# A change to a kernel

A Trainium2 kernel in raw Bass. Each change is traced through the code before it is run; then its result is given, and at the end why.

## The kernel

This version passes the check below. Parts that the changes do not touch are left out, as marked.

~~~python
from contextlib import ExitStack
import concourse.bass as bass
from concourse import mybir
F32 = mybir.dt.float32
BF16 = mybir.dt.bfloat16
U32 = mybir.dt.uint32
I32 = mybir.dt.int32
ALU = mybir.AluOpType
ACT = mybir.ActivationFunctionType
AX = mybir.AxisListType.X
P = 128
B, SEQ, D = 8, 256, 256
TILES = B * SEQ // P
SPARE = 4
KC = D // P
CTX = 77
H, HD, PAD = 16, 16, 32
HC = H // 4
VW = HD + 1
MEM, SH, SD_ = 64, 4, 64
SVW = SD_ + 1
# ... lines 22 to 29 left out
PACKS = {
# ... lines 31 to 35 left out
                ("ff2", FF // P * D)],
    "L1_xattn": [(w + n, c) for n in "12" for w, c in (("wq", KC * H * PAD), ("wk", KC * H * PAD),
# ... lines 38 to 44 stand in the diff
    "L3_ffn": [("cn1", KC * D), ("cn2", KC * 128), ("cn3", 64), ("cn4", 1), ("gc1", KC * 128), ("gc2", 64),
               ("gc3", 1)],
}
ROWS = {
    "L0_attn": [("v1", SH * SVW), ("b1", HID), ("b2", D)],
    "L0_xattn": [("bv", H * VW), ("bo", D)],
    "L0_ffn": [("rb", E_ROUTED)],
# ... lines 52 to 70 stand in the diff
def Bag(**things):
    return type("Bag", (), things)
def places(fields):
    at, out = 0, {}
# ... lines 75 to 80 left out
class SignalPool:
# ... lines 82 to 88 left out
    def lanes(self, name, n):
        sems = self.sems.setdefault(name, [])
        while len(sems) < n:
            sems.append(self.ctx.enter_context(self.nc.semaphore(f"{name}_{len(sems)}")))
        self.raised.setdefault(name, [0, 0])
        return sems
class Signals:
    def __init__(self, pool, stage, trips, lanes, ahead=(), **per):
        self.stage, self.trips, self.lanes, self.per = stage, trips, lanes, per
        at = {n: pool.called(stage, n) for n in per}
        self.sems = {n: pool.lanes(at[n], lanes) for n in per}
        self.before = [(sem, value) for n in ("done", "zT") if n in pool.sems
                       for sem, value in zip(pool.sems[n], pool.raised[n]) if value]
        self.base = {n: list(pool.raised[at[n]]) for n in per}
        for n, k in per.items():
            for lane in range(lanes):
                pool.raised[at[n]][lane] += trips * k + (n in ahead)
        self.ends = [pool.raised["done"][lane] for lane in (0, 1)]
    def up(self, name, lane=0):
        return self.sems[name][lane], 1
    def at(self, name, lane, trip, n):
        k = self.per[name]
        assert n <= k, (self.stage, name, n, k)
        return self.sems[name][lane], trip * k + (self.base[name][lane] + n)
class Chain:
    def __init__(self, eng, sig, lane, trip):
        self.eng, self.sig, self.lane, self.trip, self.n = eng, sig, lane, trip, 0
    def link(self, ins):
        self.n += 1
        ins.then_inc(*self.sig.up("dve_step", self.lane))
        self.eng.wait_ge(*self.sig.at("dve_step", self.lane, self.trip, self.n))
# ... lines 120 to 124 left out
class Carve:
    def __init__(self, tensor, size):
        self.tensor, self.size, self.at = tensor, size, 0
    def take(self, *shape, dt=None):
        n = 1
        for s in shape:
            n *= s
        words = n if dt is None else (n + 1) // 2
        ap = self.tensor[:, self.at:self.at + words]
        self.at += words
        assert self.at <= self.size, (self.at, self.size)
        if dt is not None:
            ap = ap.bitcast(dt)
        if len(shape) == 2:
            ap = ap.rearrange("p (a b) -> p a b", a=shape[0])
        if len(shape) == 3:
            ap = ap.rearrange("p (a b c) -> p a b c", a=shape[0], b=shape[1])
        return ap
def enter(k, eng, sig):
    for sem, value in sig.before:
        eng.wait_ge(sem, value)
    sem, value = k.loaded[sig.stage]
    if value:
        eng.wait_ge(sem, value)
def hold(k, eng, name):
    eng.sem_inc(k.held[name], 1)
# ... lines 151 to 156 left out
def w_of(k, stage, name, rows=None):
    at, n = k.pack[stage][name]
    ap = k.slot[stage][:, at:at + n]
    return ap if rows is None else ap.rearrange("p (r n) -> p r n", r=rows)
def row_of(k, stage, name):
    at, n = k.rows[stage][name]
    return k.rowslot[stage][0:1, at:at + n]
def spread_of(k, stage, name):
    at, n = k.spread[stage][name]
    return k.slot[stage][:, at:at + n]
def col_of(k, name, c=0, parts=P):
    at, _ = k.colpos[name]
    return k.cols[0:parts, at + c:at + c + 1]
def scalar_of(k, name, parts=P):
# ... lines 171 to 173 left out
    at, n = k.maskpos[name]
    return k.masks[:, at:at + n]
RSQRT_STEPS = 10
# ... lines 177 to 180 left out
    for _ in range(3):
# ... lines 182 to 184 left out
def layernorm(k, ch, src, dst, st):
    v = k.nc.vector
    for t in (0, 1):
        ins = v.bn_stats(st[:, 6 * t:6 * t + 6], src[:, t, :])
# ... lines 189 to 191 left out
        ins = v.bn_aggr(st[:, 12 + 2 * t:14 + 2 * t], st[:, 6 * t:6 * t + 6])
# ... lines 193 to 195 left out
    for t in (0, 1):
        ins = v.tensor_scalar(dst[:, t, :], src[:, t, :], st[:, 12 + 2 * t:13 + 2 * t], st[:, 18 + t:19 + t],
# ... lines 198 to 207 stand in the diff
    hold(k, dve, "vector")
    for t in (0, 1):
        k.nc.vector.bn_stats(k.stats[:, bass.ds((tile + t) * 6, 6)], k.xs[:, bass.ds(tile + t, 1), :].squeeze(1))
def norms_vector(k, dve, s):
    v = k.nc.vector
    ch = Chain(dve, s.sig, 0, 0)
    hold(k, dve, "vector")
# ... lines 215 to 221 stand in the diff
    ch.link(ins)
    ch.link(v.tensor_scalar(k.var, k.norm[:, 0:TILES, 1:2].rearrange("p t o -> p (t o)"), LN_EPS, None, ALU.add))
    rsqrt(k, ch.link, k.rstd[:, 0:TILES], k.var, k.newton)
    ch.close()
def ln_apply(k, trip, lane, lanes, dst):
    x, tiles = x_of(k, trip, lane, lanes), bass.ts(trip * lanes + lane, 2)
    norm, rstd = k.norm[:, tiles, :], k.rstd[:, tiles]
    for t in (0, 1):
        ins = k.nc.vector.tensor_scalar(dst[:, t, :], x[:, t, :], norm[:, t, 0:1], rstd[:, t:t + 1], ALU.subtract,
                                        ALU.mult)
# ... lines 232 to 241 left out
def later_z_vector(k, dve, sig, bufs, trip):
    for lane, buf in enumerate(bufs):
        dve.wait_ge(*sig.at("zT_ps", lane, trip, 1))
# ... lines 245 to 252 left out
def products(k, out, pairs, row=None, start=True):
    n = len(pairs) + (row is not None)
    for i, (lhsT, rhs) in enumerate(pairs):
        ins = k.nc.tensor.matmul(out, lhsT, rhs, start=start and i == 0, stop=i == n - 1)
    if row is not None:
        ins = k.nc.tensor.matmul(out, k.ones[0:1, 0:out.shape[0]], row, start=False, stop=True)
    return ins
def proj_feature(k, out, w, src, cols, n):
    return products(k, out, [(w[:, c, cols:cols + n], src[:, c, :]) for c in range(KC)])
def proj_token(k, out, src, t, w, row=None, kc=KC):
    return products(k, out, [(src[:, c, t:t + P], w[:, c, :]) for c in range(kc)], row)
# ... lines 264 to 266 left out
    return Bag(p=p, rounds=SELF if kind == "self" else CROSS, causal=kind == "self", width=width,
               ones=width < PAD, vw=width + (width < PAD), nk=P if kind == "self" else CTX, scale=scale, topk=topk)
# ... lines 269 to 277 left out
    buf.qT = c.take(HC, SEQ)
    buf.kT = c.take(HC, 4 * (SEQ if a.causal else CTX))
# ... lines 280 to 282 left out
    buf.raw = c.take(HC, P)
    buf.o = c.take(2, H * a.width)
    if a.width == HD:
        buf.oT = buf.raw.rearrange("p c q -> p (c q)").rearrange("p (c q) -> p c q", c=H * HD // P)
    else:
        buf.oT = c.take(H * a.width // P, SEQ)
    buf.m, buf.rec, buf.sums = c.take(H), c.take(H), c.take(H)
    if a.topk:
        buf.left = c.take(4, 512)
        buf.top = c.take(H, 4 * 8)
def place(a, r, c, i):
    chunks, nkb = a.rounds[r][1:]
    return (c, i) if nkb == 1 else (2 * (c - chunks[0]) + i // 2, i % 2 * nkb)
def scores_tensor(k, pe, sig, lane, trip, a, buf, r, banks_):
    t, chunks, nkb = a.rounds[r]
# ... lines 298 to 303 left out
    for b in banks_:
# ... lines 305 to 309 left out
        keys = cut(buf.kT[:, c, :], head=4)[:, h0:h0 + n, 0:nkb * a.nk]
# ... lines 311 to 314 left out
        ins = k.nc.tensor.matmul(out, buf.qT[:, c, t * P:(t + 1) * P], keys, start=not a.causal, stop=True,
                                 skip_group_check=a.causal)
    return ins
def half_views(k, lane, a, buf, r, lo):
    t, chunks, nkb = a.rounds[r]
# ... lines 320 to 324 left out
    s_ps, s_sb, at = half_views(k, lane, a, buf, r, lo)
# ... lines 326 to 329 left out
    left, top = half_views(k, lane, a, Bag(s=buf.left), r, lo)[1], buf.top[:, at, :]
# ... lines 331 to 345 left out
    s_ps, s_sb, at = half_views(k, lane, a, buf, r, lo)
# ... lines 347 to 353 left out
    s_ps, left, _ = half_views(k, lane, a, Bag(s=buf.left), r, lo)
# ... lines 355 to 359 left out
    s_ps, s_sb, at = half_views(k, lane, a, buf, r, lo)
# ... lines 361 to 365 left out
        ins = k.nc.scalar.activation(s_sb[:, h, :], s_ps[:, h, :], ACT.Exp, scale=a.scale, bias=m)
    ins.then_inc(*sig.up("prob", lane))
def probs_scalar(k, act, sig, lane, trip, a, buf, r, half, lo):
    _, s_sb, _ = half_views(k, lane, a, buf, r, lo)
    act.wait_ge(*sig.at(a.p + "s_sb", lane, trip, 2 * r + half + 1))
    k.nc.scalar.activation(s_sb, s_sb, ACT.Exp, scale=a.scale).then_inc(*sig.up(a.p + "prob", lane))
# ... lines 372 to 377 left out
    t, chunks, nkb = a.rounds[r]
# ... lines 379 to 394 left out
    t, chunks, nkb = a.rounds[r]
# ... lines 396 to 405 left out
    t, chunks, nkb = a.rounds[r]
# ... lines 407 to 420 left out
    t, chunks, nkb = a.rounds[r]
    at, n = chunks[0], len(chunks)
# ... lines 423 to 428 left out
        ins = k.nc.tensor.transpose(bank(k, lane, 1)[:, c * P:(c + 1) * P], buf.raw[:, c, :], k.ident[:, :])
# ... lines 430 to 432 left out
    t, chunks, nkb = a.rounds[r]
    at, n = 4 * chunks[0], 4 * len(chunks)
    e = a.width
    rec = buf.rec[:, 0:n]
# ... lines 437 to 447 left out
def attention_tensor(k, pe, sig, trip, a, bufs, after_first=None):
    for lane, r, before, other, turned in attention_units(a):
# ... lines 450 to 455 left out
            scores_tensor(k, pe, sig, lane, trip, a, buf, r, (2, 3)).then_inc(*sig.up(a.p + "s_ps", lane))
# ... lines 457 to 463 left out
            scores_tensor(k, pe, sig, lane, trip, a, buf, r, (1,)).then_inc(*sig.up(a.p + "s_ps", lane))
def attention_scalar(k, act, sig, trip, a, bufs, after_first=None):
    for lane, r, before, other, turned in attention_units(a):
# ... lines 467 to 482 left out
def attention_vector(k, dve, sig, trip, chains, a, bufs, after_first=None, lane_done=None):
    for lane, r, before, other, turned in attention_units(a):
        ch, buf = chains[lane], bufs[lane]
# ... lines 486 to 516 left out
def out_tensor(k, pe, sig, lane, trip, a, buf, w, row, kc=KC):
    pe.wait_ge(*sig.at(a.p + "oT", lane, trip, 1))
    for t in (0, 1):
        ins = proj_token(k, bank(k, lane, 0)[:, t * D:(t + 1) * D], buf.oT, t * P, w, row, kc)
    ins.then_inc(*sig.up("out_ps", lane))
def residual_vector(k, dve, sig, lane, trip, i=0):
# ... lines 523 to 527 left out
def zT_tensor(k, pe, sig, trip, bufs, at=1):
    for lane, buf in enumerate(bufs):
        pe.wait_ge(*sig.at("z", lane, trip, 1))
        transpose_z_tensor(k, pe, sig, lane, trip, buf.z, bank(k, lane, at)).then_inc(*sig.up("zT_ps", lane))
def zT_scalar(k, act, sig, trip, bufs, at=1):
# ... lines 533 to 539 left out
    for _ in range(lanes):
        bufs.append(Bag(z=c.take(2, D), zT=c.take(KC, SEQ), st=c.take(22)))
    return c, bufs
def cross_qkv_tensor(k, pe, sig, lane, trip, a, buf, stage, n=""):
# ... lines 544 to 547 left out
    wq, wk, wv = (w_of(k, stage, w + n, KC) for w in ("wq", "wk", "wv"))
# ... lines 549 to 557 left out
        ins = k.nc.scalar.activation(buf.qT[:, c, :], bank(k, lane, c // 2)[:, c % 2 * SEQ:(c % 2 + 1) * SEQ],
                                     ACT.Identity, bias=col_of(k, bq, c))
# ... lines 560 to 563 left out
    at, _ = k.colpos[bk]
# ... lines 565 to 568 left out
    v.tensor_copy(buf.v[0:CTX, 0, :], bank(k, lane, 3)[0:CTX, 0:H * VW]).then_inc(*sig.up(a.p + "kv", lane))
def keys_vector(k, dve, sig, bufs):
    for buf in bufs:
        ins = k.nc.vector.memset(buf.kT, 0.0)
# ... lines 573 to 578 left out
def xattn_plan(k, stage, topk):
    a = attention("cross", topk=topk)
    c, bufs = lane_buffers(k)
    for buf in bufs:
        buf.ctxT = c.take(KC, CTX)
        attention_buffers(c, a, buf)
    more = {"kept": 2} if topk else {}
    norms = norms_plan(k, stage)
    sig = Signals(k.signals, stage, B // 2, 2, AHEAD, z=1, zT_ps=1, zT=1, ctx=1, qkv_ps=1, q=1, kv=1, oT_ps=1, oT=1,
                  out_ps=1, done=1, dve_step=k.steps[stage], **attention_signals(a), **more)
    return Bag(norms=norms, a=a, bufs=bufs, sig=sig, stage=stage)
def xattn_tensor(k, pe, s):
    enter(k, pe, s.sig)
    zT_tensor(k, pe, s.sig, 0, s.bufs)
    with pe.Fori(0, s.sig.trips) as trip:
        cross_qkv_tensor(k, pe, s.sig, 0, trip, s.a, s.bufs[0], s.stage)
        second = lambda: cross_qkv_tensor(k, pe, s.sig, 1, trip, s.a, s.bufs[1], s.stage)
        if not s.a.topk:
            second()
        attention_tensor(k, pe, s.sig, trip, s.a, s.bufs, second if s.a.topk else None)
        for lane, buf in enumerate(s.bufs):
            oT_tensor(k, pe, s.sig, lane, trip, s.a, buf)
        zT_tensor(k, pe, s.sig, trip + 1, s.bufs)
        for lane, buf in enumerate(s.bufs):
            out_tensor(k, pe, s.sig, lane, trip, s.a, buf, w_of(k, s.stage, "wo", KC), row_of(k, s.stage, "bo"))
def xattn_scalar(k, act, s):
    enter(k, act, s.sig)
    zT_scalar(k, act, s.sig, 0, s.bufs)
    with act.Fori(0, s.sig.trips) as trip:
        q_scalar(k, act, s.sig, 0, trip, s.a, s.bufs[0], s.stage + "_bq")
        second = lambda: q_scalar(k, act, s.sig, 1, trip, s.a, s.bufs[1], s.stage + "_bq")
        if not s.a.topk:
            second()
        attention_scalar(k, act, s.sig, trip, s.a, s.bufs, second if s.a.topk else None)
        for lane, buf in enumerate(s.bufs):
            oT_scalar(k, act, s.sig, lane, trip, s.a, buf)
        zT_scalar(k, act, s.sig, trip + 1, s.bufs)
def xattn_vector(k, dve, s):
    enter(k, dve, s.sig)
    norms_vector(k, dve, s.norms)
    first_z_vector(k, s.sig, s.bufs)
    keys_vector(k, dve, s.norms.keys, s.bufs)
    with dve.Fori(0, s.sig.trips) as trip:
        chains = [Chain(dve, s.sig, lane, trip) for lane in (0, 1)]
        for lane in (0, 1):
            stats_vector(k, dve, s.sig, lane, trip)
        cross_kv_vector(k, dve, s.sig, 0, trip, s.a, s.bufs[0], s.stage + "_bk")
        second = lambda: cross_kv_vector(k, dve, s.sig, 1, trip, s.a, s.bufs[1], s.stage + "_bk")
        if not s.a.topk:
            second()
        attention_vector(k, dve, s.sig, trip, chains, s.a, s.bufs, second if s.a.topk else None)
        later_z_vector(k, dve, s.sig, s.bufs, trip)
        for lane, buf in enumerate(s.bufs):
            residual_vector(k, dve, s.sig, lane, trip)
        for ch in chains:
            ch.close()
def xattn_gpsimd(k, pool, s):
    enter(k, pool, s.sig)
    with pool.Fori(0, s.sig.trips) as trip:
        for lane, buf in enumerate(s.bufs):
            context_gpsimd(k, pool, s.sig, lane, trip, buf)
# ... lines 640 to 1613 left out
GROUPS = NH1 // 4
# ... lines 1615 to 1719 left out
def L2_attn_scalar(k, act, s):
    sig, a = s.sig, k.nc.scalar.activation
    enter(k, act, sig)
    with act.Fori(0, sig.trips) as trip:
        for lane, buf in enumerate(s.bufs):
            act.wait_ge(*sig.at("zT_ps", lane, trip, 1))
            a(buf.zT.rearrange("p c t -> p (c t)"), k.ps[:, 3 * lane, :], ACT.Copy).then_inc(*sig.up("zT", lane))
        for lane, buf in enumerate(s.bufs):
            for g in range(GROUPS):
                act.wait_ge(*sig.at("s_ps", lane, trip, g + 1))
# ... lines 1730 to 1733 left out
                a(s.prob[:, g % 2], k.ps[:, 3 * (g % 2):3 * (g % 2) + 3, :], ACT.Exp, scale=NH1 ** -0.5)\
                    .then_inc(*sig.up("prob", lane))
# ... lines 1736 to 1742 left out
def L2_attn_vector(k, dve, s):
# ... lines 1744 to 1750 left out
    with dve.Fori(0, sig.trips) as trip:
# ... lines 1752 to 1756 left out
        for lane, buf in enumerate(s.bufs):
# ... lines 1758 to 1761 left out
            v.tensor_copy(buf.v1[:, :, :, 0:1],
                          k.ps[:, 3 * lane + 1, 0:2 * NH1].rearrange("p (t h o) -> p t h o", t=2, o=1))\
                .then_inc(*sig.up("kv", lane))
# ... lines 1765 to 1769 left out
            split_vector(k, ch.link, qkm, buf.rest[0:NH1], buf.parts[0:NH1]).then_inc(*sig.up("parts", lane))
        for lane, buf in enumerate(s.bufs):
            for pair in range(GROUPS // 2):
# ... lines 1773 to 1775 left out
                v.tensor_copy(buf.raw[:, 2 * pair:2 * pair + 2, :].rearrange("p g t -> p (g t)"),
                              k.ps[:, 6 + pair % 2, :]).then_inc(*sig.up("raw", lane))
        for lane, buf in enumerate(s.bufs):
            ch = chains[lane]
            out, sums, rec = (buf.oT[0:NH1, i, :] for i in range(3))
            dve.wait_ge(*s.moved.at("heads", lane, trip, 2 * 4 * 16))
            ch.link(v.reciprocal(rec, sums))
            v.tensor_tensor(out, out, rec, ALU.mult).then_inc(*sig.up("oT", lane))
        for lane, buf in enumerate(s.bufs):
            ch = chains[lane]
            x = x_of(k, trip, lane)
            dve.wait_ge(*sig.at("out_ps", lane, trip, 1))
            v.tensor_tensor(x, x, k.ps[:, lane, :].rearrange("p (t d) -> p t d", t=2), ALU.add)\
                .then_inc(*sig.up("done", lane))
# ... lines 1790 to 1795 stand in the diff
    buf.seT, buf.norm, buf.slots = c.take(KC, SLOTS), c.take(3 * SC), w_of(k, "L2_ffn", "slots", SC)
    buf.ex = c.take(SC, SEQ)
# ... lines 1798 to 1803 left out
    norms = norms_plan(k, "L2_ffn")
# ... lines 1805 to 1841 left out
def combined_tensor(k, pe, s, e):
# ... lines 1843 to 1847 left out
    ins.then_inc(*s.sig.up("out_ps"))
def slot_zT_tensor(k, pe, s, f, first):
# ... lines 1850 to 1853 left out
    transpose_z_tensor(k, pe, s.sig, 0, f, s.buf.zn, k.ps[:, 0, :]).then_inc(*s.sig.up("zT_ps"))
# ... lines 1855 to 2289 left out
def L3_ffn_scalar(k, act, s):
    sig, a = s.sig, k.nc.scalar.activation
    enter(k, act, sig)
    with act.Fori(0, sig.trips) as trip:
        def net(i):
            for lane, buf in enumerate(s.bufs):
# ... lines 2296 to 2301 left out
                elif i == 2:
                    ins = a(buf.g2b[0:64, :], g[0:64, 8:9].broadcast_to([64, P]), ACT.Gelu,
                            bias=col_of(k, "L3_ffn_gb2", 0, 64))
# ... lines 2305 to 2308 left out
        for i in range(CYCLES):
            for lane, buf in enumerate(s.bufs):
                act.wait_ge(*sig.at("oT_ps", lane, trip, i + 1))
                a(buf.zT.rearrange("p c t -> p (c t)"), bank(k, lane, 0), ACT.Copy).then_inc(*sig.up("oT", lane))
            if i == 0:
                net(1)
            for lane, buf in enumerate(s.bufs):
                act.wait_ge(*sig.at("hid_ps", lane, trip, 3 * i + 1))
                for c in range(KC):
                    ins = a(buf.h1[:, c, :], bank(k, lane, 1)[:, c * SEQ:(c + 1) * SEQ], ACT.Gelu,
                            bias=col_of(k, "L3_ffn_cb1", c))
# ... lines 2320 to 2372 left out
def store_sync(k, sp, s, out):
    with sp.Fori(0, s.sig.trips) as trip:
        for lane in (0, 1):
            sp.wait_ge(*s.sig.at("done", lane, trip, 1))
            sp.dma_start(out[bass.ts(trip * 2 + lane, 2), :, :].rearrange("t p d -> p t d"), x_of(k, trip, lane))\
                .then_inc(s.sig.sems["stored"][lane], 16)
# ... lines 2379 to 2385 stand in the diff
    with ctx:
        sb = lambda name, shape, dt=F32: ctx.enter_context(nc.sbuf_tensor(name, shape, dt))
        k = Bag(nc=nc, pack={}, rows={}, spread={}, slot={}, rowslot={}, loaded={}, steps=STEPS)
        sizes = {}
        for st in STAGES:
            k.pack[st], n = places(PACKS[st])
            _, m = places(ROWS[st])
# ... lines 2393 to 2407 left out
        k.norm, k.stats = sb("norm", [P, TILES + SPARE, 2]), sb("stats", [P, (SPARE + TILES) * 6])
        k.rstd = sb("rstd", [P, TILES + SPARE])[:, :]
# ... lines 2410 to 2415 stand in the diff
        k.cols = sb("cols", [P, n])
        k.scalars = sb("scalars", [P, len(SCALARS)])
# ... lines 2418 to 2427 left out
        sem = lambda name: ctx.enter_context(nc.semaphore(name))
# ... lines 2429 to 2441 left out
        s["L0_ffn"] = experts_plan(k)
        s["L1_attn"] = block_plan(k)
# ... lines 2444 to 2456 stand in the diff
        block = ctx.enter_context(nc.Block())
        @block.sync
        def _(sp):
            def load(st):
                i = STAGES.index(st)
                if i >= 2:
                    sig = last[STAGES[i - 2]]
                    for lane in range(2):
                        sp.wait_ge(sig.sems["done"][lane], sig.ends[lane])
                n, m, _ = sizes[st]
                sem, _ = k.loaded[st]
                if n:
                    sp.dma_start(k.slot[st][:, 0:n], a["w_" + st][:, :]).then_inc(sem, 16)
                if m:
# ... lines 2471 to 2477 stand in the diff
            sp.dma_start(buf0.zT_all[:, :, B * SEQ:B * SEQ + MEM], a["memT"].rearrange("(c p) t -> p c t", p=P))\
                .then_inc(k.mem_loaded, 16)
            sp.dma_start(buf0.z_all[0:MEM, TILES * D:(TILES + 1) * D], a["mem"][:, :]).then_inc(k.mem_loaded, 16)
            for tile, name in constants:
                dst = tile[:, :, :] if name == "ctxT" else tile[:, :]
                src = a[name].rearrange("(c p) t -> p c t", p=P) if name == "ctxT" else a[name][:, :]
                sp.dma_start(dst, src).then_inc(const_loaded, 16)
            sp.dma_start(k.earlier, a["earlier"].broadcast_to([P, 64])).then_inc(const_loaded, 16)
            sp.dma_start(k.scalars[:, :], a["scalars"].broadcast_to([P, len(SCALARS)])).then_inc(const_loaded, 16)
            sp.dma_start(k.fp8_bias, a["fp8_bias"].unsqueeze(0).broadcast_to([P, D])).then_inc(const_loaded, 16)
# ... lines 2488 to 2494 left out
        def _(pool):
            pool.wait_ge(const_loaded, n_const)
# ... lines 2497 to 2503 stand in the diff
            pe.wait_ge(const_loaded, n_const)
            L0_attn_tensor(k, pe, s["L0_attn"])
            xattn_tensor(k, pe, s["L0_xattn"])
            L0_ffn_tensor(k, pe, s["L0_ffn"])
            L1_attn_tensor(k, pe, s["L1_attn"])
# ... lines 2509 to 2515 stand in the diff
            L3_ffn_tensor(k, pe, s["L3_ffn"])
        @block.scalar
        def _(act):
# ... lines 2519 to 2521 left out
            L0_ffn_scalar(k, act, s["L0_ffn"])
            L1_attn_scalar(k, act, s["L1_attn"])
# ... lines 2524 to 2530 stand in the diff
            L3_ffn_scalar(k, act, s["L3_ffn"])
        @block.vector
        def _(dve):
            L0_attn_vector(k, dve, s["L0_attn"], x_loaded, const_loaded, n_const)
            xattn_vector(k, dve, s["L0_xattn"])
            L0_ffn_vector(k, dve, s["L0_ffn"])
            L1_attn_vector(k, dve, s["L1_attn"])
# ... lines 2538 to 2544 stand in the diff
            L3_ffn_vector(k, dve, s["L3_ffn"])
ARENA = 27300
def layouts(i):
# ... lines 2548 to 2550 left out
    def chunks(w):
        n = w.shape[0] // P
        return w.reshape(n, P, -1).transpose(1, 0, 2).reshape(P, -1)
    def padded(w):
# ... lines 2555 to 2560 stand in the diff
        return out.reshape(w.shape[0], heads * (e + 1))
    def with_ones(b, heads, e):
        out = np.ones((heads, e + 1), f32)
        out[:, 0:e] = b.reshape(heads, e)
        return out.reshape(-1)
# ... lines 2566 to 2572 left out
    def put(st, **w):
        parts = [w[n] for n, _ in PACKS[st]]
        for (n, c), p in zip(PACKS[st], parts):
            assert p.shape == (P, c), (st, n, p.shape, c)
        if parts:
            a["w_" + st] = np.ascontiguousarray(np.concatenate(parts, 1), f32)
    def put_rows(st, **r):
        parts = [r[n].reshape(-1) for n, _ in ROWS[st]]
        for (n, c), p in zip(ROWS[st], parts):
            assert p.shape == (c,), (st, n, p.shape, c)
        a["r_" + st] = np.ascontiguousarray(np.concatenate(parts)[None], f32)
    st = "L0_attn"
    put(st, wq=chunks(g(st, "wq").T), wk=chunks(g(st, "wk").T), wv=chunks(widened(g(st, "wv").T, SH, SD_)),
# ... lines 2586 to 2595 stand in the diff
    put_rows(st, rb=g(st, "router_b"))
    st = "L1_attn"
    put(st, wq=chunks(padded(heads(g(st, "q_proj")))), wk=chunks(padded(heads(g(st, "k_proj")))),
        wv=chunks(widened(heads(g(st, "v_proj")), H, HD)), ff1=chunks(g(st, "ff1_w")), ff2=chunks(g(st, "ff2_w")))
# ... lines 2600 to 2617 left out
    wf, wv = np.zeros((H, HD, H, 2, HD), f32), np.zeros((H, HD, H, HD), f32)
# ... lines 2619 to 2621 left out
    put_rows(st, bf=np.tile(fb, 2 * H), bv=np.tile(fb, H), fcb=g(st, "fc_b"))
# ... lines 2623 to 2625 left out
    col = lambda b: b.reshape(-1, P).T
    pad_col = lambda b: col(padded(b.reshape(1, D)).reshape(-1))
    c = {"L0_attn_b1": col(i["L0_attn_b1"]), "L1_attn_bq": pad_col(i["L1_attn_q_bias"]),
         "L1_attn_bk": pad_col(i["L1_attn_k_bias"]), "L1_attn_ff1b": col(i["L1_attn_ff1_b"]),
         "L1_xattn_bo1": col(i["L1_xattn_bo1"]), "L2_ffn_gx": col(i["L2_ffn_gamma_x"]),
         "L2_ffn_gs": col(i["L2_ffn_gamma_slot"]), "L3_attn_g": col(i["L3_attn_gamma"]),
# ... lines 2632 to 2640 stand in the diff
        b = i["L3_ffn_" + src]
        c["L3_ffn_" + n] = low(b[:, None]) if b.shape[0] < P else col(b)
# ... lines 2643 to 2649 left out
    a["fp8_bias"] = i["L1_ffn_bias"]
    a["x"] = i["x"].reshape(TILES, P, D)
# ... lines 2652 to 2657 stand in the diff
    r, q = np.arange(P)[:, None], np.arange(P)[None, :]
    seen, all_, m = q <= r, np.ones((P, P), bool), np.arange(MEM)[None, :]
# ... lines 2660 to 2676 left out
~~~

## The check

Each version is built for the chip and then run in the instruction-level simulator with its race detector on. The run must end, and the outputs must be finite and agree with the reference within bounds. A version can fail by a data race, a semaphore race, a deadlock, NaN or inf, wrong values, a read of memory that it has not written, or a refusal by the build. The simulator fills memory that was never written with NaN and refuses most reads of bytes that still belong to an earlier tile.

## Change 1, to the kernel above

~~~diff
--- before.py
+++ after.py
@@ -38,7 +38,7 @@
                                                        ("wv", KC * H * VW), ("wo", KC * D))],
     "L1_ffn": [],
     "L2_attn": [("wqkv", KC * 3 * NH1), ("wout", D)],
-    "L2_xattn": [("wq", KC * H * PAD), ("wk", KC * H * PAD), ("wv", KC * H * VW), ("wo", KC * D)],
+    "L2_xattn": [("wq", KC * D), ("wk", KC * D), ("wv", KC * D), ("wo", KC * D)],
     "L2_ffn": [("slots", SLOTS // P * D), ("w1", KC * E_SLOT_HID), ("w2", E_SLOT_HID // P * D)],
     "L3_attn": [("wa", KC * D), ("wb", KC * D), ("wc", KC * D)],
     "L3_xattn": [("wf", KC * H * PAD), ("wv", KC * D), ("fc", 4 * D)],
@@ -52,19 +52,19 @@
     "L1_attn": [("bv", H * VW), ("ff2b", D)],
     "L1_xattn": [("bv1", H * VW), ("bv2", H * VW), ("bo2", D)],
     "L1_ffn": [], "L2_attn": [],
-    "L2_xattn": [("bv", H * VW), ("bo", D)],
+    "L2_xattn": [],
     "L2_ffn": [], "L3_attn": [],
     "L3_xattn": [("bf", H * PAD), ("bv", D), ("fcb", D)],
     "L3_ffn": [],
 }
-SPREAD = {"L1_attn": ["ln1_g", "ln1_b", "ln2_g", "ln2_b"]}
+SPREAD = {"L1_attn": ["ln1_g", "ln1_b", "ln2_g", "ln2_b"], "L2_xattn": ["bv", "bo"]}
 STAGES = list(PACKS)
 COLS = [("L0_attn_b1", 8), ("L0_xattn_bq", HC), ("L0_xattn_bk", HC), ("L1_attn_bq", HC), ("L1_attn_bk", HC),
         ("L1_attn_ff1b", 4), ("L1_xattn_bq1", HC), ("L1_xattn_bk1", HC), ("L1_xattn_bo1", KC),
-        ("L1_xattn_bq2", HC), ("L1_xattn_bk2", HC), ("L2_xattn_bq", HC), ("L2_xattn_bk", HC),
+        ("L1_xattn_bq2", HC), ("L1_xattn_bk2", HC), ("L2_xattn_bq", KC), ("L2_xattn_bk", KC),
         ("L2_ffn_gx", KC), ("L2_ffn_gs", KC), ("L3_attn_ba", KC), ("L3_attn_bb", KC), ("L3_attn_bc", KC),
         ("L3_attn_g", KC), ("L3_attn_be", KC), ("L3_attn_h0", KC), ("L3_ffn_cb1", KC), ("L3_ffn_cb2", 1),
-        ("L3_ffn_cb3", 1), ("L3_ffn_gb1", 1), ("L3_ffn_gb2", 1), ("sign", 1), ("mean", 1), ("one", 1)]
+        ("L3_ffn_cb3", 1), ("L3_ffn_gb1", 1), ("L3_ffn_gb2", 1), ("sign", 1), ("mean", 1), ("one", 1), ("halves", 2)]
 SCALARS = ["alpha", "theta", "s_in", "s_k", "cn_b4", "gc_b3", "ar"]
 MASKS = [("self", 512), ("keyA", 512), ("keyC", 512), ("swa0", 2 * (MEM + P)), ("swa1", 512),
          ("swam", 2 * MEM)]
@@ -198,10 +198,10 @@
                               ALU.subtract, ALU.mult)
     return ins
 def norms_plan(k, stage):
-    narrow_heads = "xattn" in stage or stage == "L1_attn"
-    return Bag(sig=Signals(k.signals, stage, 1, 1, dve_step=3 + RSQRT_STEPS),
-               keys=Signals(k.signals, stage, 1, 1, zeros=1) if narrow_heads else None,
-               fresh=TILES if stage == "L0_attn" else 2 if stage == "L3_attn" else 4)
+    narrow_heads = stage in ("L0_xattn", "L1_attn", "L1_xattn", "L3_xattn")
+    fresh = {"L0_attn": TILES, "L3_attn": 2, "L2_ffn": 0}.get(stage, 4)
+    return Bag(sig=Signals(k.signals, stage, 1, 1, dve_step=2 + (fresh > 0) + RSQRT_STEPS),
+               keys=Signals(k.signals, stage, 1, 1, zeros=1) if narrow_heads else None, fresh=fresh)
 def stats_vector(k, dve, sig, lane, trip, lanes=2):
     tile = trip * (2 * lanes) + (2 * lane + SPARE - 2 * lanes)
     dve.wait_ge(*sig.at("done", lane, trip, 0))
@@ -215,7 +215,10 @@
     of = lambda t: k.stats[:, 6 * (SPARE + t):6 * (SPARE + t + 1)]
     for t in range(TILES - s.fresh, TILES):
         ins = v.bn_stats(of(t), k.xs[:, SPARE + t, :])
-    ch.link(ins)
+    if s.fresh:
+        ch.link(ins)
+    else:
+        dve.wait_ge(*k.stats_ready)
     hold(k, dve, "vector")
     for t in range(TILES):
         ins = v.bn_aggr(k.norm[:, t, :], of(t))
@@ -1790,6 +1793,262 @@
             ch.close()
 SC = SLOTS // P
 SH_HALF = SLOTS // 2
+LO, HI = 0, 4
+def turned_plan(k, st):
+    c = Carve(k.arena, k.arena_size)
+    s = Bag(stage=st, z=c.take(2, D), zT=c.take(KC, SEQ), qT=[c.take(KC, SEQ) for _ in (0, 1)],
+            kT=[c.take(KC, 2 * CTX) for _ in (0, 1)], v=[c.take(H, VW) for _ in (0, 1)], m=c.take(2, 4, 4),
+            rest=c.take(2, 4, 4), parts=c.take(2, 4, PAD, dt=BF16), mT=c.take(SEQ, dt=BF16), prob=c.take(4, 4 * SEQ),
+            raw=c.take(4, SEQ), rec=c.take(2, H), o=c.take(2, D), oT=c.take(KC, SEQ), norms=norms_plan(k, st))
+    s.sig = Signals(k.signals, st, B, 1, z=1, zT_ps=1, zT=1, kv_ps=1, kv=1, q_ps=1, q=1, s_ps=2, top=2, part=4,
+                    mT_ps=1, mT=1, t_ps=2, prob=2, o_ps=2, raw=2, back_ps=1, rec=1, o=1, oT_ps=1, oT=1, out_ps=1,
+                    biased=1, done=1, stats=1)
+    k.stats_ready = s.sig.at("stats", 0, B - 1, 1)
+    return s
+def after(eng, s, name, n, i=1):
+    if n >= 0:
+        eng.wait_ge(*s.sig.at(name, 0, n, i))
+def group(i):
+    return slice(PAD * i, PAD * (i + 1))
+def x_at(k, n):
+    return k.xs[:, SPARE + 2 * n:SPARE + 2 * n + 2, :]
+def pair_scores_tensor(k, pe, s, n, t):
+    qT, kT = s.qT[n % 2], s.kT[n % 2]
+    if t == 0:
+        after(pe, s, "q", n)
+        after(pe, s, "kv", n)
+        after(pe, s, "prob", n - 1, 2)
+    else:
+        after(pe, s, "top", n, 1)
+    for c in range(KC):
+        for i in range(4):
+            ins = k.nc.tensor.matmul(k.ps[:, HI + i, c * 2 * CTX:(c + 1) * 2 * CTX],
+                                     qT[group(i), c, t * P:(t + 1) * P], kT[group(i), c, :], start=True, stop=True,
+                                     skip_group_check=True)
+    ins.then_inc(*s.sig.up("s_ps"))
+def pair_tops_vector(k, dve, s, n, t):
+    after(dve, s, "s_ps", n, t + 1)
+    k.nc.vector.tensor_reduce(s.m[:, t], k.ps[:, HI:HI + 4, 0:4 * CTX].rearrange("p i (j f) -> p i j f", j=4), AX,
+                              ALU.max).then_inc(*s.sig.up("top"))
+def tops_split_vector(k, dve, s, n):
+    v = k.nc.vector
+    part = lambda i: s.parts[:, :, :, i:12:3]
+    after(dve, s, "top", n, 2)
+    v.tensor_copy(part(0), s.m).then_inc(*s.sig.up("part"))
+    after(dve, s, "part", n, 1)
+    v.tensor_tensor(s.rest, s.m, part(0), ALU.subtract).then_inc(*s.sig.up("part"))
+    after(dve, s, "part", n, 2)
+    v.tensor_copy(part(1), s.rest).then_inc(*s.sig.up("part"))
+    after(dve, s, "part", n, 3)
+    v.tensor_tensor(part(2), s.rest, part(1), ALU.subtract).then_inc(*s.sig.up("part"))
+def tops_turn_tensor(k, pe, s, n, b):
+    after(pe, s, "part", n, 4)
+    after(pe, s, "zT", n + 1 if n + 1 < B else n)
+    out = k.ps[:, b, 0:P].bitcast(BF16)
+    for t in (0, 1):
+        ins = k.nc.tensor.transpose(out[:, t * P:(t + 1) * P], s.parts[:, t].rearrange("p i r -> p (i r)"),
+                                    k.identb[:, :])
+    ins.then_inc(*s.sig.up("mT_ps"))
+def tops_turned_scalar(k, act, s, n, b):
+    after(act, s, "mT_ps", n)
+    k.nc.scalar.activation(s.mT, k.ps[:, b, 0:P].bitcast(BF16), ACT.Copy).then_inc(*s.sig.up("mT"))
+def turned_scores_tensor(k, pe, s, n, c):
+    qT, kT = s.qT[n % 2], s.kT[n % 2]
+    if c == 0:
+        after(pe, s, "mT", n)
+    else:
+        after(pe, s, "prob", n, 1)
+    for ab in (0, 1):
+        j, at = 2 * c + ab, slice(ab * SEQ, (ab + 1) * SEQ)
+        for i in range(4):
+            k.nc.tensor.matmul(k.ps[0:CTX, HI + i, at], k.pick[group(i), j * P:j * P + CTX], s.mT[group(i), :],
+                               start=True, stop=False, skip_group_check=True)
+        for i in range(4):
+            ins = k.nc.tensor.matmul(k.ps[0:CTX, HI + i, at], kT[group(i), c, ab * CTX:(ab + 1) * CTX],
+                                     qT[group(i), c, :], start=False, stop=True, skip_group_check=True)
+    ins.then_inc(*s.sig.up("t_ps"))
+def turned_probs_scalar(k, act, s, n, c):
+    after(act, s, "t_ps", n, c + 1)
+    k.nc.scalar.activation(s.prob[0:CTX, :, c * 512:(c + 1) * 512], k.ps[0:CTX, HI:HI + 4, :], ACT.Exp, scale=0.25)\
+        .then_inc(*s.sig.up("prob"))
+def pair_outputs_tensor(k, pe, s, n, c):
+    after(pe, s, "prob", n, c + 1)
+    after(pe, s, "o", n - 1)
+    for j in (2 * c, 2 * c + 1):
+        for i in range(4):
+            ins = k.nc.tensor.matmul(k.ps[PAD * i:PAD * i + VW, LO + c, j % 2 * SEQ:(j % 2 + 1) * SEQ],
+                                     s.v[n % 2][0:CTX, 4 * j + i, :], s.prob[0:CTX, i, j * SEQ:(j + 1) * SEQ],
+                                     start=True, stop=True, skip_group_check=True)
+    ins.then_inc(*s.sig.up("o_ps"))
+def pair_raw_scalar(k, act, s, n, c):
+    after(act, s, "o_ps", n, c + 1)
+    k.nc.scalar.activation(s.raw[:, 2 * c:2 * c + 2, :].rearrange("p j q -> p (j q)"), k.ps[:, LO + c, :], ACT.Copy)\
+        .then_inc(*s.sig.up("raw"))
+def pair_back_tensor(k, pe, s, n):
+    after(pe, s, "raw", n, 2)
+    for t in (0, 1):
+        for j in range(4):
+            ins = k.nc.tensor.transpose(k.ps[:, LO + t, j * P:(j + 1) * P], s.raw[:, j, t * P:(t + 1) * P],
+                                        k.ident[:, :])
+    ins.then_inc(*s.sig.up("back_ps"))
+def pair_mean_vector(k, dve, s, n):
+    v = k.nc.vector
+    back = k.ps[:, LO:LO + 2, :].rearrange("p t (h e) -> p t h e", e=PAD)
+    after(dve, s, "back_ps", n)
+    v.reciprocal(s.rec, back[:, :, :, HD]).then_inc(*s.sig.up("rec"))
+    after(dve, s, "rec", n)
+    v.tensor_tensor(s.o.rearrange("p t (h e) -> p t h e", e=HD), back[:, :, :, 0:HD],
+                    s.rec.unsqueeze(3).broadcast_to([P, 2, H, HD]), ALU.mult).then_inc(*s.sig.up("o"))
+def turn_tensor(k, src, out):
+    for c in range(KC):
+        for t in (0, 1):
+            ins = k.nc.tensor.transpose(out[:, (2 * c + t) * P:(2 * c + t + 1) * P], src[:, t, c * P:(c + 1) * P],
+                                        k.ident[:, :])
+    return ins
+def context_kv_tensor(k, pe, s, n, b):
+    ctxT = k.ctxT[:, :, n * CTX:(n + 1) * CTX]
+    after(pe, s, "done", n - 3)
+    for c in range(KC):
+        proj_feature(k, k.ps[:, b, c * P:c * P + CTX], w_of(k, s.stage, "wk", KC), ctxT, c * P, P)
+    products(k, k.ps[0:CTX, b, 256:512], [(ctxT[:, d, :], w_of(k, s.stage, "wv", KC)[:, d, :]) for d in range(KC)])\
+        .then_inc(*s.sig.up("kv_ps"))
+def context_kv_vector(k, dve, s, n, b):
+    v = k.nc.vector
+    kT = s.kT[n % 2]
+    after(dve, s, "kv_ps", n)
+    hold(k, dve, "vector")
+    for c in range(KC):
+        for ab in (0, 1):
+            v.tensor_scalar(kT[:, c, ab * CTX:(ab + 1) * CTX], k.ps[:, b, c * P:c * P + CTX],
+                            col_of(k, s.stage + "_bk", c), col_of(k, "halves", ab), ALU.add, ALU.mult)
+    v.tensor_tensor(s.v[n % 2][0:CTX, :, 0:HD], k.ps[0:CTX, b, 256:512].rearrange("p (h e) -> p h e", h=H),
+                    spread_of(k, s.stage, "bv")[0:CTX].rearrange("p (h e) -> p h e", h=H), ALU.add)\
+        .then_inc(*s.sig.up("kv"))
+def query_tensor(k, pe, s, n, b):
+    after(pe, s, "zT", n)
+    after(pe, s, "mT", n - 1)
+    for c in range(KC):
+        ins = proj_feature(k, k.ps[:, b, c * SEQ:(c + 1) * SEQ], w_of(k, s.stage, "wq", KC), s.zT, c * P, P)
+    ins.then_inc(*s.sig.up("q_ps"))
+def query_scalar(k, act, s, n, b):
+    after(act, s, "q_ps", n)
+    for c in range(KC):
+        ins = k.nc.scalar.activation(s.qT[n % 2][:, c, :], k.ps[:, b, c * SEQ:(c + 1) * SEQ], ACT.Identity,
+                                     bias=col_of(k, s.stage + "_bq", c))
+    ins.then_inc(*s.sig.up("q"))
+def turned_z_tensor(k, pe, s, n, b):
+    after(pe, s, "z", n)
+    after(pe, s, "q", n - 1)
+    turn_tensor(k, s.z, k.ps[:, b, :]).then_inc(*s.sig.up("zT_ps"))
+def turned_z_scalar(k, act, s, n, b):
+    after(act, s, "zT_ps", n)
+    k.nc.scalar.activation(s.zT.rearrange("p c t -> p (c t)"), k.ps[:, b, :], ACT.Copy).then_inc(*s.sig.up("zT"))
+def turned_z_vector(k, dve, s, n):
+    after(dve, s, "zT_ps", n - 1)
+    hold(k, dve, "vector")
+    for t in (0, 1):
+        ins = k.nc.vector.tensor_scalar(s.z[:, t, :], k.xs[:, SPARE + 2 * n + t, :], k.norm[:, 2 * n + t, 0:1],
+                                        k.rstd[:, 2 * n + t:2 * n + t + 1], ALU.subtract, ALU.mult)
+    ins.then_inc(*s.sig.up("z"))
+def turned_done_vector(k, dve, s, n, b):
+    x = x_at(k, n)
+    after(dve, s, "out_ps", n)
+    after(dve, s, "biased", n)
+    k.nc.vector.tensor_tensor(x, x, k.ps[:, b, :].rearrange("p (t d) -> p t d", t=2), ALU.add)\
+        .then_inc(*s.sig.up("done"))
+    after(dve, s, "done", n)
+    hold(k, dve, "vector")
+    for t in (0, 1):
+        ins = k.nc.vector.bn_stats(k.stats[:, 6 * (SPARE + 2 * n + t):6 * (SPARE + 2 * n + t + 1)],
+                                   k.xs[:, SPARE + 2 * n + t, :])
+    ins.then_inc(*s.sig.up("stats"))
+def L2_xattn_tensor(k, pe, s):
+    enter(k, pe, s.sig)
+    turned_z_tensor(k, pe, s, 0, 3)
+    context_kv_tensor(k, pe, s, 0, 2)
+    query_tensor(k, pe, s, 0, 3)
+    for n in range(B + 1):
+        if n < B:
+            pair_scores_tensor(k, pe, s, n, 0)
+        if n:
+            pair_outputs_tensor(k, pe, s, n - 1, 1)
+        if n + 1 < B:
+            turned_z_tensor(k, pe, s, n + 1, 3)
+        if n < B:
+            pair_scores_tensor(k, pe, s, n, 1)
+        if n + 1 < B:
+            context_kv_tensor(k, pe, s, n + 1, 2)
+        if n:
+            pair_back_tensor(k, pe, s, n - 1)
+        if n < B:
+            tops_turn_tensor(k, pe, s, n, 3)
+            turned_scores_tensor(k, pe, s, n, 0)
+        if n:
+            after(pe, s, "o", n - 1)
+            after(pe, s, "kv", min(n + 1, B - 1))
+            turn_tensor(k, s.o, k.ps[:, 2, :]).then_inc(*s.sig.up("oT_ps"))
+        if n + 1 < B:
+            query_tensor(k, pe, s, n + 1, 3)
+        if n < B:
+            turned_scores_tensor(k, pe, s, n, 1)
+        if n:
+            after(pe, s, "oT", n - 1)
+            for t in (0, 1):
+                ins = proj_token(k, k.ps[:, 2, t * D:(t + 1) * D], s.oT, t * P, w_of(k, s.stage, "wo", KC))
+            ins.then_inc(*s.sig.up("out_ps"))
+        if n < B:
+            pair_outputs_tensor(k, pe, s, n, 0)
+def L2_xattn_scalar(k, act, s):
+    enter(k, act, s.sig)
+    turned_z_scalar(k, act, s, 0, 3)
+    query_scalar(k, act, s, 0, 3)
+    for n in range(B + 1):
+        if n:
+            pair_raw_scalar(k, act, s, n - 1, 1)
+        if n + 1 < B:
+            turned_z_scalar(k, act, s, n + 1, 3)
+        if n < B:
+            tops_turned_scalar(k, act, s, n, 3)
+            turned_probs_scalar(k, act, s, n, 0)
+        if n:
+            after(act, s, "oT_ps", n - 1)
+            k.nc.scalar.activation(s.oT.rearrange("p c t -> p (c t)"), k.ps[:, 2, :], ACT.Copy)\
+                .then_inc(*s.sig.up("oT"))
+        if n + 1 < B:
+            query_scalar(k, act, s, n + 1, 3)
+        if n < B:
+            turned_probs_scalar(k, act, s, n, 1)
+            pair_raw_scalar(k, act, s, n, 0)
+def L2_xattn_vector(k, dve, s):
+    v = k.nc.vector
+    enter(k, dve, s.sig)
+    v.memset(s.parts, 0.0)
+    for n in (0, 1):
+        v.memset(s.v[n][:, :, HD:VW], 1.0)
+    norms_vector(k, dve, s.norms)
+    turned_z_vector(k, dve, s, 0)
+    context_kv_vector(k, dve, s, 0, 2)
+    turned_z_vector(k, dve, s, 1)
+    for n in range(B + 1):
+        if n < B:
+            pair_tops_vector(k, dve, s, n, 0)
+            pair_tops_vector(k, dve, s, n, 1)
+            tops_split_vector(k, dve, s, n)
+        if n + 1 < B:
+            context_kv_vector(k, dve, s, n + 1, 2)
+        if n:
+            pair_mean_vector(k, dve, s, n - 1)
+        if n + 2 < B:
+            turned_z_vector(k, dve, s, n + 2)
+        if n:
+            turned_done_vector(k, dve, s, n - 1, 2)
+def L2_xattn_gpsimd(k, pool, s):
+    enter(k, pool, s.sig)
+    for n in range(B):
+        x = x_at(k, n)
+        after(pool, s, "z", n)
+        k.nc.gpsimd.tensor_tensor(x, x, spread_of(k, s.stage, "bo").unsqueeze(1).broadcast_to([P, 2, D]), ALU.add)\
+            .then_inc(*s.sig.up("biased"))
 def slots_plan(k):
     c, bufs = lane_buffers(k, 1)
     buf = bufs[0]
@@ -2379,7 +2638,7 @@
     for lane in (0, 1):
         sp.wait_ge(*s.sig.at("stored", lane, s.sig.trips - 1, 16))
 STEPS = dict(window_mem=2, window=4, grad_mem=4, grad=3, update=2, memory=2, L0_xattn=34, L0_ffn=20, L1_attn=42,
-             L1_xattn=15, fp8_prep=26, L1_ffn=11, L2_attn=9, L2_xattn=6, slots_prep=13, L2_ffn=16, L3_attn=21, L3_xattn=6,
+             L1_xattn=15, fp8_prep=26, L1_ffn=11, L2_attn=9, slots_prep=13, L2_ffn=16, L3_attn=21, L3_xattn=6,
              L3_ffn=7)
 def build(nc, a):
     ctx = ExitStack()
@@ -2410,6 +2669,7 @@
         k.var, k.newton = (sb(n, [P, TILES])[:, :] for n in ("var", "newton"))
         k.ctxT = sb("ctxT", [P, KC, B * CTX])
         k.ident, k.identb = sb("ident", [P, P]), sb("identb", [P, P], BF16)
+        k.pick = sb("pick", [P, 4 * P], BF16)
         k.maskpos, n = places(MASKS)
         k.masks = sb("masks", [P, n], BF16)
         k.colpos, n = places(COLS)
@@ -2444,13 +2704,13 @@
         s["L1_xattn"] = two_attentions_plan(k)
         s["L1_ffn"] = fp8_plan(k)
         s["L2_attn"] = width_one_plan(k)
-        s["L2_xattn"] = xattn_plan(k, "L2_xattn", False)
+        s["L2_xattn"] = turned_plan(k, "L2_xattn")
         s["L2_ffn"] = slots_plan(k)
         s["L3_attn"] = scan_plan(k)
         s["L3_xattn"] = features_plan(k)
         s["L3_ffn"] = coupling_plan(k)
         last = {st: (s[st].memory if st == "L0_attn" else s[st].sig) for st in STAGES}
-        constants = [(k.ctxT, "ctxT"), (k.ident, "ident"), (k.identb, "identb"), (k.masks, "masks"), (k.cols, "cols"),
+        constants = [(k.ctxT, "ctxT"), (k.ident, "ident"), (k.identb, "identb"), (k.pick, "pick"), (k.masks, "masks"), (k.cols, "cols"),
                      (k.ones, "ones"), (k.fp8_kernel_t, "fp8_kernel")]
         n_const = 16 * (len(constants) + 3)
         buf0 = s["L0_attn"].buf
@@ -2471,7 +2731,7 @@
                     sp.dma_start(k.rowslot[st][0:1, row_start[st]:row_start[st] + m], a["r_" + st][:, :])\
                         .then_inc(sem, 16)
                 for name in SPREAD.get(st, []):
-                    sp.dma_start(spread_of(k, st, name), a["L1_attn_" + name].unsqueeze(0).broadcast_to([P, D]))\
+                    sp.dma_start(spread_of(k, st, name), a[st + "_" + name].unsqueeze(0).broadcast_to([P, D]))\
                         .then_inc(sem, 16)
             sp.dma_start(k.xs[:, SPARE:SPARE + TILES, :], a["x"].rearrange("t p d -> p t d")).then_inc(x_loaded, 16)
             load("L0_attn")
@@ -2497,7 +2757,7 @@
             L0_attn_gpsimd(k, pool, s["L0_attn"])
             xattn_gpsimd(k, pool, s["L0_xattn"])
             xattn_gpsimd(k, pool, s["L1_xattn"])
-            xattn_gpsimd(k, pool, s["L2_xattn"])
+            L2_xattn_gpsimd(k, pool, s["L2_xattn"])
             xattn_gpsimd(k, pool, s["L3_xattn"])
         @block.tensor
         def _(pe):
@@ -2509,7 +2769,7 @@
             L1_xattn_tensor(k, pe, s["L1_xattn"])
             L1_ffn_tensor(k, pe, s["L1_ffn"])
             L2_attn_tensor(k, pe, s["L2_attn"])
-            xattn_tensor(k, pe, s["L2_xattn"])
+            L2_xattn_tensor(k, pe, s["L2_xattn"])
             L2_ffn_tensor(k, pe, s["L2_ffn"])
             L3_attn_tensor(k, pe, s["L3_attn"])
             L3_xattn_tensor(k, pe, s["L3_xattn"])
@@ -2524,7 +2784,7 @@
             L1_xattn_scalar(k, act, s["L1_xattn"])
             L1_ffn_scalar(k, act, s["L1_ffn"])
             L2_attn_scalar(k, act, s["L2_attn"])
-            xattn_scalar(k, act, s["L2_xattn"])
+            L2_xattn_scalar(k, act, s["L2_xattn"])
             L2_ffn_scalar(k, act, s["L2_ffn"])
             L3_attn_scalar(k, act, s["L3_attn"])
             L3_xattn_scalar(k, act, s["L3_xattn"])
@@ -2538,7 +2798,7 @@
             L1_xattn_vector(k, dve, s["L1_xattn"])
             L1_ffn_vector(k, dve, s["L1_ffn"])
             L2_attn_vector(k, dve, s["L2_attn"])
-            xattn_vector(k, dve, s["L2_xattn"])
+            L2_xattn_vector(k, dve, s["L2_xattn"])
             L2_ffn_vector(k, dve, s["L2_ffn"])
             L3_attn_vector(k, dve, s["L3_attn"])
             L3_xattn_vector(k, dve, s["L3_xattn"])
@@ -2555,6 +2815,8 @@
         out = np.zeros((w.shape[0], H, PAD), f32)
         out[:, :, 0:HD] = w.reshape(w.shape[0], H, HD)
         return out.reshape(w.shape[0], H * PAD)
+    def paired(w):
+        return w.reshape(-1, KC, 2, 4, HD).transpose(0, 1, 3, 2, 4).reshape(-1, D)
     def widened(w, heads, e):
         out = np.zeros((w.shape[0], heads, e + 1), f32)
         out[:, :, 0:e] = w.reshape(w.shape[0], heads, e)
@@ -2586,10 +2848,14 @@
         wo=chunks(g(st, "wo").T), lin1=chunks(g(st, "lin1").T), lin2=chunks(g(st, "lin2").T),
         w1T=chunks(g(st, "w1").T), w2T=chunks(g(st, "w2").T), w2=chunks(g(st, "w2")))
     put_rows(st, v1=with_ones(np.zeros(D, f32), SH, SD_), b1=g(st, "b1"), b2=g(st, "b2"))
-    for st in ("L0_xattn", "L2_xattn"):
-        put(st, wq=chunks(padded(g(st, "Wq").T)), wk=chunks(padded(g(st, "Wk").T)),
-            wv=chunks(widened(g(st, "Wv").T, H, HD)), wo=chunks(g(st, "Wo").T))
-        put_rows(st, bv=with_ones(g(st, "bv"), H, HD), bo=g(st, "bo"))
+    st = "L0_xattn"
+    put(st, wq=chunks(padded(g(st, "Wq").T)), wk=chunks(padded(g(st, "Wk").T)),
+        wv=chunks(widened(g(st, "Wv").T, H, HD)), wo=chunks(g(st, "Wo").T))
+    put_rows(st, bv=with_ones(g(st, "bv"), H, HD), bo=g(st, "bo"))
+    st = "L2_xattn"
+    put(st, wq=chunks(paired(g(st, "Wq").T)), wk=chunks(paired(g(st, "Wk").T)), wv=chunks(g(st, "Wv").T),
+        wo=chunks(g(st, "Wo").T))
+    a["L2_xattn_bv"], a["L2_xattn_bo"] = g(st, "bv"), g(st, "bo")
     st = "L0_ffn"
     up = lambda n: np.concatenate([chunks(w) for w in list(g(st, "routed_" + n)) + list(g(st, "shared_" + n))], 1)
     put(st, router=chunks(g(st, "router_w")), w1=up("w1"), w3=up("w3"), w2=up("w2"))
@@ -2632,9 +2898,11 @@
          "L3_attn_be": col(i["L3_attn_beta"]), "L3_attn_h0": col(i["L3_attn_h0"]),
          "sign": np.where(np.arange(P) % PAD < HD, 1.0, -1.0)[:, None], "mean": np.full((P, 1), 1.0 / SEQ),
          "one": np.ones((P, 1))}
-    for n in ("L0_xattn_bq", "L0_xattn_bk", "L1_xattn_bq1", "L1_xattn_bk1", "L1_xattn_bq2", "L1_xattn_bk2",
-              "L2_xattn_bq", "L2_xattn_bk"):
+    for n in ("L0_xattn_bq", "L0_xattn_bk", "L1_xattn_bq1", "L1_xattn_bk1", "L1_xattn_bq2", "L1_xattn_bk2"):
         c[n] = pad_col(i[n])
+    for n in ("L2_xattn_bq", "L2_xattn_bk"):
+        c[n] = col(paired(i[n].reshape(1, D)).reshape(-1))
+    c["halves"] = (np.arange(P)[:, None] // HD % 2 == np.arange(2)[None, :]).astype(f32)
     for n in ("ba", "bb", "bc"):
         c["L3_attn_" + n] = col(i["L3_attn_" + n])
     for n, src in (("cb1", "cn_b1"), ("cb2", "cn_b2"), ("cb3", "cn_b3"), ("gb1", "gc_b1"), ("gb2", "gc_b2")):
@@ -2652,6 +2920,8 @@
     a["ctxT"] = np.ascontiguousarray(i["ctx_1024"].reshape(B * CTX, D).T)
     a["mem"], a["memT"] = i["L0_attn_mem"], np.ascontiguousarray(i["L0_attn_mem"].T)
     a["ident"] = np.eye(P, dtype=f32)
+    pick = -(np.arange(P)[:, None, None] % PAD // 3 == np.arange(4)[None, :, None]).astype(f32)
+    a["pick"] = np.ascontiguousarray(np.broadcast_to(pick, (P, 4, P)).reshape(P, 4 * P)).astype(bf16)
     a["identb"] = np.eye(P).astype(bf16)
     a["ones"] = np.ones((1, SEQ), f32)
     a["earlier"] = np.tril(np.ones((8, 8), f32), -1).reshape(1, 64)
~~~

### Trace

1. The diff, in order.
- PACKS/ROWS/SPREAD/COLS: L2_xattn weights become 256 wide, bv and bo become spread rows, bq and bk shrink to KC columns, `halves` (2 columns) is new.
- `norms_plan`: keys by explicit list, `fresh` 0 for L2_ffn, dve_step 12 or 13.
- `norms_vector`: link, or a wait on `k.stats_ready`.
- New block: `turned_plan` and its helpers; PSUM banks 0-1 (outputs), 2 (kv, oT, out), 3 (z, q, mT), 4-7 (scores); the semaphores of `s.sig`.
- STEPS drops L2_xattn; `k.pick` is a new bf16 [128,512] constant, added to `constants`.
- The load of spread rows uses `st`; five engine calls are swapped.
- Host: `paired`, `halves`, `pick`, bv and bo arrays.

2. Head layout. `paired` sends head 8c+4ab+i to partition 32i+16ab+e of chunk c. `halves` is one where p//16%2 == ab, so `kT[:, c, ab]` keeps exactly that half. With j=2c+ab the head is 4j+i, the index used by `s.v[...][0:CTX, 4 * j + i, :]`. Score columns c·154+ab·77+f equal j·77+f, matching the reduce over `0:4 * CTX` (308). After `pair_back_tensor` the column is 128j+32i+e = 32h+e, so `back[..., HD]` is the sum of head h. `wo` stays in natural order and `s.o` is natural. Consistent.

3. Subtracted maximum. `parts[..., i:12:3]` picks 0,3,6,9, then 1,4,7,10, then 2,5,8,11, four elements each, matching j. Rows 12-31 come from `v.memset(s.parts, 0.0)`. The turned row is 32i+3j+part; `pick` is -1 where p%32//3 == j. Each pick matmul gives -m, then kT·qT adds with start=False. Does a second `start=True` clear a live sum? For ab=0 all pick and kT matmuls end before ab=1 starts, so bits cleared by first_mm (the Trainium skill's PSUM page: whole bank per quadrant) belong to a finished sum. Exp takes 0.25 of the shifted score, which is 16^-0.5.

4. Tiles and banks. Row tiles i write banks 4+i only, in both score forms, so two row tiles never share a bank. Outputs of `pair_outputs_tensor` are column tiles 32i..32i+16 of one bank, disjoint quadrants, each start=True.

5. Does `pair_raw_scalar` read rows 17-31 of a group unwritten? At n=0, banks 0 and 1 hold L2_attn's output, read there as the whole `k.ps[:, lane, :]` for lanes 0 and 1. From n=1, `pair_back_tensor` has filled all 512 columns on 128 partitions. Those rows land in columns e=17..31, which the mean does not read.

6. First trips on PE. Prologue: z(0) into bank 3, kv(0) into bank 2, q(0) into bank 3 after zT(0). n=0: scores need q0 and kv0; z(1) waits q(0), which frees bank 3; scores t=1 wait top 1; kv(1) waits nothing by number (n-3=-2), yet kv(0) was already waited. `tops_turn` waits part 4 and zT(1); turned scores wait mT(0), and part 4 implies top 2 was read; q(1) waits mT(0); turned scores c=1 wait prob 1. ACT runs zT1, mT0, prob, q1, prob, raw in the same order. DVE runs two tops, split, kv(1), z(2) after zT_ps(1). No circle.

7. n=1: scores wait prob(0,2); `pair_outputs(0,1)`, z(2), scores, kv(2), back(0) after raw 2, then the o turn after o(0) and kv(2), out after oT(0), outputs(1,0) after o(0). DVE's order (tops, split, kv(2), mean(0), z(3), done(0)) meets each. n=4: kv(5) waits done(2), which DVE raises in its trip 3 after out_ps(2) of PE trip 3. No circle.

8. Bank 2 at the end. In trips 7 and 8 no `context_kv_tensor` runs, so its wait on done(n-2) vanishes. Can the turn of o(6) overwrite out(5) while DVE reads it? PE waits `after(pe, s, "o", n - 1)`, o(6). DVE raises it in trip 7, after `turned_done_vector(5)` in trip 6, which itself executes `after(dve, s, "done", n)`. So o(6) implies done(5); likewise o(7) implies done(6). Closed.

9. Double buffers. qT, kT and v of parity n are rewritten for n+2 only after q_ps(n+2) or kv_ps(n+2); PE issues those matmuls after its last reads at n (turned scores; `pair_outputs(n,1)` precedes kv(n+2) in trip n+1). The tensor-engine page states that matmuls complete in program order, so the increment covers the reads. prob halves are rewritten after t_ps, behind the outputs of n-1. raw waits o_ps, issued after the previous back; oT waits oT_ps, issued after the previous projection. parts is rewritten after s_ps of the next n, issued after the turn. zT is rewritten after zT_ps, and PE waited q(n-1). z is rewritten after zT_ps(n-1).

10. Same-engine reads on DVE: top to copy, copy to subtract, rest to parts, rec to o, done to bn_stats each have a wait between them. The memsets of parts and v precede the norms chain and the kv increment on a FIFO queue.

11. GpSimd writes x(n) after z(n), so after DVE's z read and after norms. DVE's residual waits `biased`. Operands are SBUF fp32, with a broadcast bo loaded before `enter` passes. Is the loaded count right with two spread rows? The lines forming `k.loaded` and `k.spread` are left out; the printed load loop issues one 16 per name for any stage.

12. Counts per stage, lane 0: z is 2+6=8; zT_ps, zT, kv, q 8 each; s_ps, top, t_ps, prob, o_ps, raw 16; part 32; the rest 8. All equal 8·per. Loading a later stage indexes `sig.sems["done"][1]`: `lanes` returns the whole list, already two long, and `ends` covers both. The renaming in `called` is left out. raw changes raiser from DVE to ACT between stages, ordered by `enter`.

13. L2_ffn norms: the stats of all 16 tiles are written in `turned_done_vector` at 6(SPARE+2n+t), the address `of` reads. `stats_ready` is the eighth increment. Links: aggregate, add, ten rsqrt steps = 12 = the new dve_step.

14. Legality. No operation has two PSUM tensor inputs; bf16 PSUM is written only by transpose in even aligned pairs and read by ACT. Arena: 9704 of 27300 words. The new constant adds 1 KiB per partition while the L2_xattn pack falls from 3104 to 2048 words plus 512 spread. `pick` counts toward `n_const` through `len(constants)`.

15. Weighing: no step leaves an open access. The riskiest is PE's reuse of bank 2 in trips 7 and 8; the wait on `o` for n-1, raised behind done(n-2) on DVE, closes it. Residual risk lies in the omitted lines for spread placement, load counts and semaphore naming. The forecast is a pass.

Verdict before the run: it passes the check (chance of passing: 84 in 100).

### Result

The version passed the check. It also gave the right result on a Trainium2 chip.

## Why change 1 passed

A near version deadlocked:

~~~text
DeadlockException: Deadlock detected!
simulate(): machine quiescent with 40 timeline(s) still parked — deadlock:
  core 0 I-12308: parked on SemWait { wait: SyncWait { sync_type: semaphore, id: 128, ant_name: Some("of_stage_2_0"), wait_mode: sem_ge_imm, wait_value: Some(1382), wait_reg: None }, receive_overhead_ns: 7 }
  core 0 I-180: parked on SemWait { wait: SyncWait { sync_type: semaphore, id: 100, ant_name: Some("done_0"), wait_mode: sem_ge_imm, wait_value: Some(63), wait_reg: None }, receive_overhead_ns: 0 }
[cut]
~~~

From that version to this one:

~~~diff
--- before.py
+++ after.py
@@ -199,5 +199,5 @@
     return ins
 def norms_plan(k, stage):
-    narrow_heads = "xattn" in stage or stage == "L1_attn"
+    narrow_heads = stage in ("L0_xattn", "L1_attn", "L1_xattn", "L3_xattn")
     fresh = {"L0_attn": TILES, "L3_attn": 2, "L2_ffn": 0}.get(stage, 4)
     return Bag(sig=Signals(k.signals, stage, 1, 1, dve_step=2 + (fresh > 0) + RSQRT_STEPS),
~~~

The most breakable place is the shared semaphore ledger. `Signals.__init__` reserves `pool.raised[at[n]][lane] += trips * k + (n in ahead)` when a plan is built, whether or not any engine raises the count. Later plans take their `base` from it, and `at` adds that base to every wait.

The old `xattn_vector` paid the keys reservation by calling `keys_vector(k, dve, s.norms.keys, s.bufs)`. The new `L2_xattn_vector` makes no such call and fills kT with `halves`. The line that keeps the ledger right is `narrow_heads = stage in ("L0_xattn", "L1_attn", "L1_xattn", "L3_xattn")`, which gives L2_xattn `keys=None`.

The near version kept `"xattn" in stage`. It reserved `zeros=1` for L2_xattn with no increment behind it, so later waits on the semaphore that carries `zeros` stood one above what could be reached. The message shows I-12308 parked on `of_stage_2_0` at 1382. Which name this semaphore carries is not shown: the body of `called` is left out. I-180, parked on `done_0` at 63, is likely a follower of the stall. The `narrow_heads` line is the only one that differs. The rule, that a reserved count must be raised where later waits on its semaphore add it to their base, comes from the code.

The trace in hindsight. The pass rests on steps 6 to 8 for the order of waits and on step 12 for the counts. Step 12 counts only the names of the new `s.sig` and tests neither `keys` nor `zeros`. Step 1 notes "keys by explicit list" and no later step returns to it, so the line the near version broke was not examined. Recounted, z is 8, part is 32 and the arena is 9704 words. Step 1 has one false number: the diff swaps four engine calls (GpSimd, tensor, scalar and vector), not five; the verdict does not rest on it. Steps 11 and 12 rested on left-out lines for the load counts and `called`, and step 13 for the body of `rsqrt`. The result settles those doubts for this version: the load counts, the shared names and the 12 links hold.

To carry over. When a stage gets its own engine functions but still uses a shared plan helper, match each count the helper reserves on a cumulative semaphore with an increment in the new code, the helper's optional groups included.
